# A change to a kernel

A Trainium2 kernel in raw Bass. Each change is traced through the code before it is run; then its result is given, and at the end why.

## The inputs

From the reference program:

~~~python
kernel_name = 'mk_flamingo_gated_d1_seqx_r4_e6a9f2'
~~~

The reference program's inputs, by name, type and shape:

~~~text
x: float32 [4, 512, 256]
ctx_1024: float32 [4, 1024, 256]
g_xattn: float32 [1]
g_ffn: float32 [1]
L0_xattn_cos: float32 [1024, 32]
L0_xattn_sin: float32 [1024, 32]
L0_xattn_ln_lat_g: float32 [256]
L0_xattn_ln_lat_b: float32 [256]
L0_xattn_ln_ctx_g: float32 [256]
L0_xattn_ln_ctx_b: float32 [256]
L0_xattn_Wq: float32 [256, 1024]
L0_xattn_Wkv: float32 [256, 2048]
L0_xattn_Wo: float32 [1024, 256]
L0_xattn_bo: float32 [256]
L0_ffn_w1: float32 [4, 256, 1024]
L0_ffn_b1: float32 [4, 1024]
L0_ffn_w2: float32 [4, 1024, 256]
L0_ffn_b2: float32 [4, 256]
L0_ffn_wr: float32 [256, 4]
L0_ffn_br: float32 [4]
~~~

## The kernel

This version passes the check below. Parts that the changes do not touch are left out, as marked.

~~~python
from contextlib import ExitStack
import concourse.bass as bass
from concourse import mybir
ALU = mybir.AluOpType
ACT = mybir.ActivationFunctionType
F32 = mybir.dt.float32
F32R = mybir.dt.float32r
EPS = 1e-5
CLIP = 11.0
EXP_LOW, EXP_HIGH = 1.6701700790245659e-05, 59874.14171519782
def flamingo_kernel(nc, x, ctx_in, g_xattn, g_ffn, cos, sin, lat_g, lat_b, ctx_g, ctx_b, w_q, w_kv, w_o, b_o,
                    w_1, b_1, w_2, b_2, w_r, b_r, out):
    P = 128
    B, N, D = x.shape
# ... lines 15 to 17 left out
    DH = 2 * HALF
    E, _, HID = w_1.shape
    KT = D // P
    UNITS = INNER // (4 * DH)
    UW = 4 * DH
    ST = S // P
    NT = N // P
# ... lines 25 to 27 left out
    PAIRS = 2 * UNITS
    MT = HID // P
    EARLY = (B - 1) * NT
    TS = 256
    SLOT_TILES = (2 * EARLY * P) // TS + E - 1
    JOBS = SLOT_TILES + E
    assert (P, KT, ST, NT, STEPS, DH, N) == (128, 2, 8, 4, ST, 64, 512)
    with ExitStack() as stack:
# ... lines 36 to 55 left out
        gb_sp = sb("gb_sp", [2, E * MT], F32R)
# ... lines 57 to 62 left out
        xacc = sb("xacc", [B * NT, D])
# ... lines 64 to 81 left out
        index = sb("index", [16])
# ... lines 83 to 85 left out
        route = sb("route", [2, EARLY], mybir.dt.int32)
        owner = sb("owner", [16], mybir.dt.int32)
        gate2 = sb("gate2", [2, EARLY])
        b1k = sb("b1k", [SLOT_TILES * MT])
        gbk = sb("gbk", [SLOT_TILES * MT])
# ... lines 91 to 101 left out
        b1t = sb("b1t", [E * MT])
        gb = sb("gb", [E * MT])
# ... lines 104 to 107 left out
        fgate = gates2[:, 3:4]
        f_logit = f_gates[:, 0:64].rearrange("p (t e) -> p t e", e=E)
        f_tmp = f_gates[:, 64:128].rearrange("p (t e) -> p t e", e=E)
        f_rank = f_gates[:, 128:192].rearrange("p (t e) -> p t e", e=E)
        f_gate = f_gates[:, 192:256].rearrange("p (t e) -> p t e", e=E)
        f_max = f_gates[:, 256:272]
        f_sum = f_gates[:, 272:288]
        f_inv = f_gates[:, 288:304]
# ... lines 116 to 120 left out
        csum = recip[:, 0:D]
        f_rows = lat_r[:]
        b2b = acc[:, 0, :].rearrange("p (e d) -> p e d", e=E)
# ... lines 124 to 175 left out
        l_tr = sem("l_tr")
# ... lines 177 to 205 left out
        o_ready = sem("o_ready")
# ... lines 207 to 230 left out
        ld_b2 = sem("ld_b2")
# ... lines 232 to 242 left out
        f_lout = sem("f_lout")
        f_chain = sem("f_chain")
        f_diff = sem("f_diff")
        f_exp = sem("f_exp")
# ... lines 247 to 259 left out
        y_out = sem("y_out")
        cs_mm = sem("cs_mm")
        cs_chain = sem("cs_chain")
        fin = sem("fin")
        stored = sem("stored")
# ... lines 265 to 270 left out
        def pair_no(b, p):
            return b * PAIRS + p
        QH = N // 2
# ... lines 274 to 280 left out
        def k_part(u, t, part):
            return kst[:, u % 2, :, part, t * P:(t + 1) * P]
        HALVES = 2 * B
        EH = EARLY // 2
        R_NORM, R_TURN = STEPS + 1, STEPS + 2
        R_RANK = R_TURN + EH + 1
        LATE_TILE = 4
# ... lines 288 to 291 left out
        def piece_of(piece, part):
            at = (piece // 2) * 4096 + part * 2048 + (piece % 2) * 1024
            return big[0][:, at:at + 1024]
# ... lines 295 to 307 left out
        def w_of(job, half, part):
            at = half * 4096 + part * 2048
            return big[job % 2][:, at:at + 2048]
        def attention(eng, before, step):
# ... lines 312 to 314 left out
            with eng.Fori(0, B - 1) as b:
# ... lines 316 to 318 left out
            for u in range(1, UNITS):
                for s in range(STEPS):
                    step(B - 1, u, s, True)
# ... lines 322 to 326 left out
        def next_pair(b, p):
            return (b, p + 1) if p + 1 < PAIRS else (b + 1, 0)
        block = stack.enter_context(nc.Block())
        @block.sync
        def _(sp):
            def bcast(v):
                return v.rearrange("(a n) -> a n", a=1).to_broadcast([P, v.shape[0]])
# ... lines 334 to 342 left out
            def load_wo(b, u, last):
# ... lines 344 to 347 left out
                for g in range(4):
                    half, h = g // 2, g % 2
                    at = h * DH + half * 32
                    sp.dma_start(w_raw[g * 32:(g + 1) * 32], w_o[u * UW:(u + 1) * UW, :].rearrange("(q p) n -> p q n", p=P)
                                 [at:at + 32]).then_inc(ld_wo, 16)
# ... lines 353 to 356 left out
            def before():
# ... lines 358 to 364 left out
                sp.dma_start(xacc[:, 0:NT, :], x[0].rearrange("(a p) d -> p a d", p=P)).then_inc(ld_x[0], 16)
# ... lines 366 to 378 left out
                for t in range(1, B):
                    sp.dma_start(xacc[:, t * NT:(t + 1) * NT, :], x[t].rearrange("(a p) d -> p a d", p=P)).then_inc(ld_x[1], 16)
            def step(b, u, s, last):
# ... lines 382 to 390 left out
                if last and i == STEPS:
                    sp.wait_ge(zeroed, 1)
                    sp.dma_start(xs_d[:].rearrange("(t p) d -> p t d", p=P),
                                 zeros.unsqueeze(1).to_broadcast([P, SLOT_TILES * TS // P, D])).then_inc(slots_clear, 16)
                if last and u == UNITS - 1:
# ... lines 396 to 398 left out
                    for piece, at in enumerate((1, 1, 4, 5)):
                        if s == at:
# ... lines 401 to 405 left out
            def load_piece(piece, e):
                sp.wait_ge(pv_done, (B - 1) * BS + BS - STEPS)
# ... lines 408 to 417 left out
            def load_weights(job):
# ... lines 419 to 425 left out
                for half in range(2):
                    if job == 1 and half == 0:
                        sp.wait_ge(p_ready, PIECES)
                    elif job < 3:
                        sp.wait_ge(den_ready if job == 2 else pv_done, B * (PAIRS if job == 2 else BS))
# ... lines 431 to 436 left out
                sp.dma_start(ys_d[k * TS:(k + 1) * TS, :].rearrange("(i p) d -> p i d", p=P),
                             y_st[:, k % 2, :].rearrange("p (i d) -> p i d", i=2)).then_inc(y_stored[k % 2], 16)
            attention(sp, before, step)
            load_weights(1)
            load_weights(2)
            sp.wait_ge(den_ready, B * PAIRS)
            sp.dma_start(b2b, b_2.rearrange("(a e) n -> a e n", a=1).to_broadcast([P, E, D])).then_inc(ld_b2, 16)
            for k in range(SLOT_TILES):
                if k:
                    store_slots(k - 1)
                    load_weights(k + 2)
                if k + 2 < SLOT_TILES:
                    load_slots(k + 2)
# ... lines 450 to 459 stand in the diff
            def ctx_scale(b, t):
                pool.wait_ge(c_ag, tile_no(b, t) + 1)
                g.tensor_tensor(c_rs[:, t % 4, 0:1], c_mv[:, t % 4, 1:2], eps[:, 0:1], ALU.add).then_inc(c_e1, 1)
                pool.wait_ge(c_e1, tile_no(b, t) + 1)
                g.tensor_tensor(c_rs[:, t % 4, 1:2], c_rs[:, t % 4, 0:1], mhalf[:, 0:1], ALU.pow).then_inc(c_rstd, 1)
            def lat_scale(b):
                pool.wait_ge(l_ag, b * NT + NT)
                v = l_mv[:, :, 1]
                e1, r, w, e2 = (l_rs[:, i, :] for i in range(4))
                n = [b * 6]
                def chain(ins):
                    n[0] = n[0] + 1
                    ins.then_inc(l_ch, 1)
                    pool.wait_ge(l_ch, n[0])
                chain(g.tensor_tensor(e1, v, eps[:, 0:NT], ALU.add))
                chain(g.tensor_tensor(r, e1, mhalf[:, 0:NT], ALU.pow))
                chain(g.tensor_tensor(w, r, r, ALU.mult))
                chain(g.tensor_tensor(w, w, v, ALU.mult))
                chain(g.tensor_tensor(w, w, eps[:, 0:NT], ALU.add))
                chain(g.tensor_tensor(e2, w, mhalf[:, 0:NT], ALU.pow))
                g.tensor_tensor(e1, e2, r, ALU.mult).then_inc(l_scale, 1)
            def wq_low(b, u):
                pool.wait_ge(wq_high, b * UNITS + u + 1)
                g.tensor_tensor(wq[:, 1], w_raw[:], wq[:, 0].bitcast(F32), ALU.subtract).then_inc(wq_ready, 1)
            def wo_low(b, u):
                pool.wait_ge(wo_high, b * UNITS + u + 1)
                g.tensor_tensor(wo[:, 1], w_raw[:], wo[:, 0].bitcast(F32), ALU.subtract).then_inc(wo_ready, 1)
            def rotate(b, u, t):
# ... lines 488 to 490 left out
                g.tensor_tensor(rot_s[:].rearrange("p (h a c) -> p h a c", h=4, a=2), kh[:, :, ::-1, :],
                                sinb[:, t].unsqueeze(1).to_broadcast([P, 4, 2, HALF]), ALU.mult).then_inc(rot2, 1)
                pool.wait_ge(rot1, n + 1)
                pool.wait_ge(rot2, n + 1)
                g.tensor_tensor(k_rot[:], rot_c[:], rot_s[:], ALU.add).then_inc(rot, 1)
            def rows_scale(lo, hi):
                pool.wait_ge(f_kept, hi // NT)
                n = hi - lo
                g.tensor_tensor(f_rs[:, 0, lo:hi], f_mv[:, lo:hi, 1], eps[:, 0:1].to_broadcast([P, n]), ALU.add).then_inc(f_eps, 1)
                pool.wait_ge(f_eps, 1 if lo == 0 else 2)
                g.tensor_tensor(f_rs[:, 1, lo:hi], f_rs[:, 0, lo:hi], mhalf[:, 0:1].to_broadcast([P, n]),
                                ALU.pow).then_inc(f_rstd, 1)
            def piece_low(piece):
                pool.wait_ge(p_high, piece + 1)
                g.tensor_tensor(piece_of(piece, 1), piece_raw(piece), piece_of(piece, 0).bitcast(F32),
                                ALU.subtract).then_inc(p_ready, 1)
            def scatter(n):
                j, r = (n // 2 + 4) % EARLY, n % 2
                if n == 0:
                    pool.wait_ge(r_routed, 1)
                    pool.wait_ge(slots_clear, 16)
                    pool.wait_ge(f_norm, EARLY)
                if n == 16:
                    pool.wait_ge(f_again, 4)
                g.indirect_dma_start(xs_d[:], bass.IndirectOffsetOnAxis(ap=route[:, r, j:j + 1], axis=0),
                                     x_row(j) if n < 16 else more[:, j, :], None,
                                     bounds_check=SLOT_TILES * TS - 1, oob_is_err=False).then_inc(scattered[n // 8], 16)
            def gather(n):
                if n == 0:
                    pool.wait_ge(y_stored[0], 16 * ((SLOT_TILES + 1) // 2))
                    pool.wait_ge(y_stored[1], 16 * (SLOT_TILES // 2))
                    pool.wait_ge(h_mm, SLOT_TILES * MT)
                j, r = n // 2, n % 2
                g.indirect_dma_start(y_row(n), None, ys_d[:],
                                     bass.IndirectOffsetOnAxis(ap=route[:, r, j:j + 1], axis=0),
                                     bounds_check=SLOT_TILES * TS - 1, oob_is_err=False).then_inc(gathered[n // 6], 16)
            def w_low(job, chunk):
                half, c = chunk // 4, chunk % 4
                cols = slice(c * 512, (c + 1) * 512)
                pool.wait_ge(w_high[half], (job - 1) * 4 + c + 1)
                low = g.tensor_tensor(w_of(job, half, 1)[:, cols], raw_of(job, half)[:, cols],
                                      w_of(job, half, 0)[:, cols].bitcast(F32), ALU.subtract)
                if c == 3:
                    low.then_inc(w_ready[half], 1)
            def before():
# ... lines 536 to 544 left out
                g.iota(index[:], pattern=[[1, 16]], base=0, channel_multiplier=0,
                       allow_small_or_imprecise_dtypes=True).then_inc(const2, 1)
                g.iota(spans[:], pattern=[[TS, 6]], base=0, channel_multiplier=0,
                       allow_small_or_imprecise_dtypes=True).then_inc(const2, 1)
                for t in range(SLOTS):
                    if t < ST:
                        ctx_scale(0, t)
                    if t == 3:
                        pool.wait_ge(const, 6)
                    if 0 <= t - 3 < ST:
                        rotate(0, 0, t - 3)
                    if t == 3:
                        lat_scale(0)
                    if t == 5:
                        wq_low(0, 0)
# ... lines 560 to 565 stand in the diff
                    wq_low(*next_unit(b, u))
                if s == 7:
                    wo_low(b, u)
                if not last and 0 <= i - SCALE < ST:
                    ctx_scale(b + 1, i - SCALE)
                if not last and i == L_NORM - 1:
                    lat_scale(b + 1)
                if last and i == STEPS:
# ... lines 574 to 587 stand in the diff
            attention(pool, before, step)
            for job in range(1, JOBS):
                for chunk in range(2 * 4):
# ... lines 591 to 599 stand in the diff
            def bcast(v):
                return v.rearrange("(a n) -> a n", a=1).to_broadcast([P, v.shape[0]])
            def k_split(b, u, t):
                act.wait_ge(k_tr, kv_no(b, u, t) + 1)
                a.activation(k_part(u, t, 0), tr[:, 0:UW].rearrange("p (j s) -> p j s", j=2), ACT.Copy).then_inc(k_out, 1)
            def kv_evac(b, u, t):
                act.wait_ge(kv_ready, kv_no(b, u, t) + 1)
                wait(act, rot, kv_no(b, u, t))
                a.activation(k_raw[:], kv[:, 0:UW], ACT.Copy).then_inc(kraw_out, 1)
                a.activation(val[:, u % 2, t, :], kv[:, UW:2 * UW], ACT.Copy).then_inc(kv_out, 1)
            def ctx_affine(b, t, bank, high=True):
                act.wait_ge(c_tr, tile_no(b, t) + 1)
                wait(act, c_ready, tile_no(b, t))
                for dst in ((ctx_t[:, 0, :, t * P:(t + 1) * P], c_aff) if high else (c_aff,)):
# ... lines 614 to 617 left out
            def lat_affine(b, hf, bank):
                act.wait_ge(l_tr, b * 2 + hf + 1)
# ... lines 620 to 648 left out
            def x_out(hf):
# ... lines 650 to 652 left out
                if hf >= EH:
                    if hf == EH:
                        act.wait_ge(wo_mm, B * UNITS * 2)
# ... lines 656 to 660 left out
            def w_round(job, chunk):
                half, c = chunk // 4, chunk % 4
                cols = slice(c * 512, (c + 1) * 512)
                if c == 0:
                    act.wait_ge(f_ldw[job % 2][half], 16 * ((job + 1) // 2))
                    if job > 1:
                        act.wait_ge((h_mm, y_mm)[half], (job - 1) * MT)
# ... lines 668 to 693 left out
            def step(b, u, s, last):
# ... lines 695 to 705 left out
                if c == 1 and not (is_first(b, u) and s == 1):
                    o_round(*((b, p - 1) if p else (b - 1, PAIRS - 1)))
# ... lines 708 to 718 left out
                if c == 1 and not (last and p == PAIRS - 1):
# ... lines 720 to 722 left out
                if last and i == R_RANK + 1:
                    act.wait_ge(f_diff, 1)
                    a.activation(f_tmp[:, 0:EARLY, :], f_logit[:, 0:EARLY, :], ACT.Exp).then_inc(f_exp, 1)
# ... lines 726 to 730 left out
            def gelu(n):
                job, m = n // MT, n % MT
# ... lines 733 to 735 left out
                at = n if routed else n - SLOT_TILES * MT
                bias = (b1k if routed else b1t)[:, at:at + 1]
                a.activation(h, h, ACT.Gelu, bias=bias).then_inc(h_act, 1)
            a.activation(gb[:], b1t[:], ACT.Gelu).then_inc(gb_done, 1)
            act.wait_ge(r_biased, 1)
            a.activation(gbk[:], b1k[:], ACT.Gelu).then_inc(gbk_done, 1)
            for n in range(JOBS * MT):
                job, m = n // MT, n % MT
                gelu(n)
                if job + 1 < JOBS:
                    w_round(job + 1, m)
                if n == 1:
                    o_round(B - 1, PAIRS - 1)
                if job + 1 < SLOT_TILES and m == 3:
# ... lines 750 to 756 stand in the diff
        def _(dve):
            v = nc.vector
            def ctx_stats(b, t):
                dve.wait_ge(ld_ctx[t % 4], b * (16 * ST // 4) + 16 * (t // 4 + 1))
                v.bn_stats(c_bn[:, t % 4, :], rows[:, t % 4, :]).then_inc(c_st, 1)
            def ctx_aggregate(b, t):
                v.bn_aggr(c_mv[:, t % 4, :], c_bn[:, t % 4, :]).then_inc(c_ag, 1)
            def ctx_norm(b, t):
                dve.wait_ge(c_rstd, tile_no(b, t) + 1)
                v.tensor_scalar(rows[:, t % 4, :], rows[:, t % 4, :], c_mv[:, t % 4, 0:1], c_rs[:, t % 4, 1:2],
                                ALU.subtract, ALU.mult).then_inc(c_norm, 1)
            def ctx_low(b, t):
                dve.wait_ge(c_affd, tile_no(b, t) + 1)
                v.tensor_tensor(ctx_t[:, 1, :, t * P:(t + 1) * P], c_aff[:], ctx_t[:, 0, :, t * P:(t + 1) * P].bitcast(F32),
                                ALU.subtract).then_inc(c_ready, 1)
            def ctx_split(t):
# ... lines 773 to 775 left out
                v.tensor_tensor(ctx_t[:, 1, :, t * P:(t + 1) * P], c_aff[:], ctx_t[:, 0, :, t * P:(t + 1) * P].bitcast(F32),
                                ALU.subtract).then_inc(c_ready, 1)
            def k_low(b, u, t):
                dve.wait_ge(k_out, kv_no(b, u, t) + 1)
                v.tensor_tensor(k_part(u, t, 1), tr[:, 0:UW].rearrange("p (j s) -> p j s", j=2),
                                k_part(u, t, 0).bitcast(F32), ALU.subtract).then_inc(k_ready, 1)
            def lat_stats(b, t):
                first = isinstance(b, int) and b == 0
                dve.wait_ge(ld_x[0 if first else 1], 16 if first else 16 * (B - 1))
                row = xacc[:, t, :] if isinstance(b, int) else xacc[:, bass.ds(b * NT + t, 1), :].rearrange("p a d -> p (a d)")
# ... lines 786 to 788 left out
            def lat_norm(b, t):
                dve.wait_ge(l_scale, b + 1)
                row = xacc[:, t, :] if isinstance(b, int) else xacc[:, bass.ds(b * NT + t, 1), :].rearrange("p a d -> p (a d)")
                v.tensor_scalar(lat_r[:, t, :], row, l_mv[:, t, 0:1], l_rs[:, 0, t:t + 1],
                                ALU.subtract, ALU.mult).then_inc(l_norm, 1)
            def lat_low(b, hf):
                dve.wait_ge(l_affd, b * 2 + hf + 1)
                sl = slice(hf * QH, (hf + 1) * QH)
                v.tensor_tensor(lat_t[:, 1, :, sl], l_aff[:], lat_t[:, 0, :, sl].bitcast(F32),
                                ALU.subtract).then_inc(l_ready, 1)
            def wkv_low(u):
                dve.wait_ge(wkv_h, u + 1)
                for w in range(2):
                    cols = slice(w * INNER + u * UW, w * INNER + (u + 1) * UW)
                    last = v.tensor_tensor(wkv[:, 1, :, cols], wkv_raw[:, u, :, w, :], wkv[:, 0, :, cols].bitcast(F32),
                                           ALU.subtract)
                last.then_inc(wkv_ready, 1)
            def rot_cos(b, u, t):
                wait(dve, k_tr, kv_no(b, u, t))
                dve.wait_ge(kv_out, kv_no(b, u, t) + 1)
                v.tensor_tensor(rot_c[:].rearrange("p (h c) -> p h c", h=8), kv[:, 0:UW].rearrange("p (h c) -> p h c", h=8),
                                cosb[:, t].unsqueeze(1).to_broadcast([P, 8, HALF]),
                                ALU.mult).then_inc(rot1, 1)
            def q_low(b, p):
                dve.wait_ge(q_high, pair_no(b, p) + 1)
                v.tensor_tensor(q_sp[:, p % 2, 1, :], mi[:], q_sp[:, p % 2, 0, :].bitcast(F32), ALU.subtract).then_inc(q_ready, 1)
# ... lines 815 to 818 left out
            def sums(b, u, s, i):
# ... lines 820 to 823 left out
                if c == 1:
                    wait(dve, den_ready, q)
                    v.tensor_tensor(acc[:, i, :], prob[:, 0, i, :], prob[:, 1, i, :], ALU.add).then_inc(summed[i], 1)
                else:
                    dve.wait_ge(summed[i], q * 3 + c - 1)
                    v.tensor_tensor(acc[:, i, :], acc[:, i, :], prob[:, s % 2, i, :], ALU.add).then_inc(summed[i], 1)
            def reciprocals(b, p):
# ... lines 831 to 834 left out
                for to in range(2):
                    for half in range(2):
                        last = v.reciprocal(rc[to * DH:(to + 1) * DH, half * 8:(half + 1) * 8],
# ... lines 838 to 840 left out
                v.transpose(recip[:], rc[:].unsqueeze(2).to_broadcast([P, N // 32, 32])).then_inc(rec_done, 1)
            def normalise(b, p):
                dve.wait_ge(pv_done, (pair_no(b, p) + 1) * CH)
                dve.wait_ge(rec_done, pair_no(b, p) + 1)
                v.tensor_tensor(recip[:], pv[:], recip[:], ALU.mult).then_inc(o_norm, 1)
            def o_low(b, p):
                dve.wait_ge(o_high, pair_no(b, p) + 1)
                v.tensor_tensor(o_sp[:, 1, p % 2, :], recip[:], o_sp[:, 0, p % 2, :].bitcast(F32),
                                ALU.subtract).then_inc(o_ready, 1)
            def residual(b, u, hf):
                dve.wait_ge(wo_mm, (b * UNITS + u) * 2 + hf + 1)
                if isinstance(b, int):
                    dst = xacc[:, b * NT + 2 * hf:b * NT + 2 * hf + 2, :]
                else:
                    dst = xacc[:, bass.ds(b * NT + 2 * hf, 2), :]
                v.scalar_tensor_tensor(dst, mi[:].rearrange("p (a d) -> p a d", a=2), tgate, dst,
                                       ALU.mult, ALU.add).then_inc(wo_out, 1)
            def before():
                for t in range(SLOTS):
# ... lines 860 to 869 left out
                    if t == 2:
                        dve.wait_ge(ld_rope, 16 * 2)
                        v.tensor_scalar(sinb[:, :, 0, :], sinb[:, :, 1, :], -1.0, None, ALU.mult).then_inc(const, 1)
# ... lines 873 to 890 left out
            def step(b, u, s, last):
# ... lines 892 to 895 left out
                last_pair = (b, p - 1) if p else (b - 1, PAIRS - 1)
                has_last = not (is_first(b, u) and s < CH)
                if c == 2 and not (last and p == PAIRS - 1):
# ... lines 899 to 931 left out
                if last and i == R_RANK + 2:
# ... lines 933 to 966 left out
                if last and i == R_RANK:
                    rank_gates(0, EARLY)
                if last and i == R_RANK + 2:
                    last_gates(0, EARLY)
                    route_done()
                if last and i == R_RANK + 3:
                    route_owners()
                if last and i == R_RANK + 4:
                    route_biases()
                if last and i == R_RANK + 7:
# ... lines 977 to 981 left out
            def rows_bias(j, first):
                if first == 0:
                    dve.wait_ge(ld_bo, 16)
                row = row_at(xacc, j)
                v.scalar_tensor_tensor(row, bo_b[:], tgate, row, ALU.mult, ALU.add).then_inc(f_bias, 1)
            def rows_stats(j, t):
                v.bn_stats(f_bn[:, t, :], row_at(xacc, j)).then_inc(f_stat, 1)
# ... lines 989 to 994 left out
            def rows_norm(hf):
                dve.wait_ge(f_rstd, 1 if hf < EH else 2)
                if hf == 0:
                    dve.wait_ge(c_tr, B * ST)
                if hf == EH + 1:
                    dve.wait_ge(f_tr, EH + 1)
                for i in range(2):
# ... lines 1002 to 1005 left out
                    v.tensor_scalar(dst, xacc[:, j, :], f_mv[:, j, 0:1], f_rs[:, 1, j:j + 1],
                                    ALU.subtract, ALU.mult).then_inc(f_norm, 1)
            def rows_again():
                dve.wait_ge(scattered[0], 16 * 8)
                for j in range(4):
                    v.tensor_scalar(more[:, j, :], xacc[:, j, :], f_mv[:, j, 0:1], f_rs[:, 1, j:j + 1],
                                    ALU.subtract, ALU.mult).then_inc(f_again, 1)
            def logits(hf, src):
                dve.wait_ge(f_lmm, hf + 1)
                v.tensor_tensor(f_logit[:, 2 * hf:2 * hf + 2, :], src.rearrange("p (t e) -> p t e", e=E),
                                brb[:].unsqueeze(1).to_broadcast([P, 2, E]), ALU.add).then_inc(f_lout, 1)
            n_chain = [0]
            def chain(ins):
# ... lines 1019 to 1032 stand in the diff
                            ins = v.tensor_tensor(to[:, :, e0:e1], lg[:, :, j:j + 1].to_broadcast([P, R, e1 - e0]),
                                                  lg[:, :, e0:e1], op)
                    chain(ins)
                    if j:
# ... lines 1037 to 1052 stand in the diff
                before_me = tr[:, UW:UW + EARLY * E].rearrange("p (t e) -> p t e", e=E)
                totals = tr[:, UW + EARLY * E:UW + 2 * EARLY * E].rearrange("p (t e) -> p e t", e=E)
                chain(v.tensor_reduce(r_num, totals, mybir.AxisListType.X, ALU.add))
                chain(v.tensor_tensor(r_over, r_num.unsqueeze(2).to_broadcast([P, E, 6]),
                                      spans[:].unsqueeze(1).to_broadcast([P, E, 6]), ALU.is_gt))
                chain(v.tensor_reduce(r_tiles, r_over, mybir.AxisListType.X, ALU.add))
                chain(v.tensor_scalar(r_base[:, 0:1], r_tiles[:, 0:1], 0.0, None, ALU.mult))
                for e in range(1, E):
                    chain(v.tensor_tensor(r_base[:, e:e + 1], r_base[:, e - 1:e], r_tiles[:, e - 1:e], ALU.add))
                v.scalar_tensor_tensor(r_pos, r_base.unsqueeze(1).to_broadcast([P, EARLY, E]), float(TS), before_me,
                                       ALU.mult, ALU.add).then_inc(r_read, 1)
            def route_done():
                dve.wait_ge(r_read, 1)
                rank, gate = f_rank[:, 0:EARLY, :], f_gate[:, 0:EARLY, :]
                v.scalar_tensor_tensor(r_sel[:, 0], rank, 0.0, r_pos, ALU.is_equal, ALU.mult)
                chain(v.scalar_tensor_tensor(r_sel[:, 1], rank, 1.0, r_pos, ALU.is_equal, ALU.mult))
                chain(v.tensor_reduce(r_slot, r_sel, mybir.AxisListType.X, ALU.add))
                v.tensor_copy(route[:], r_slot).then_inc(r_routed, 1)
                v.scalar_tensor_tensor(r_sel[:, 0], rank, 0.0, gate, ALU.is_equal, ALU.mult)
                chain(v.scalar_tensor_tensor(r_sel[:, 1], rank, 1.0, gate, ALU.is_equal, ALU.mult))
                chain(v.tensor_reduce(gate2[:], r_sel, mybir.AxisListType.X, ALU.add))
            def route_owners():
                chain(v.tensor_tensor(r_after, index[:, 0:SLOT_TILES].unsqueeze(2).to_broadcast([P, SLOT_TILES, E - 1]),
                                      r_base[:, 1:E].unsqueeze(1).to_broadcast([P, SLOT_TILES, E - 1]), ALU.is_ge))
                chain(v.tensor_reduce(r_owner, r_after, mybir.AxisListType.X, ALU.add))
                v.tensor_copy(owner[:, 0:SLOT_TILES], r_owner).then_inc(r_owned, 1)
            def route_biases():
                b1e = b1t[:].rearrange("p (e m) -> p e m", e=E)
                for e in range(E):
                    ins = v.scalar_tensor_tensor(r_bias[:, e], r_owner.unsqueeze(2).to_broadcast([P, SLOT_TILES, MT]), float(e),
                                                 b1e[:, e].unsqueeze(1).to_broadcast([P, SLOT_TILES, MT]),
                                                 ALU.is_equal, ALU.mult)
                chain(ins)
                v.tensor_reduce(b1k[:].rearrange("p (k m) -> p k m", m=MT), r_bias.rearrange("p e k m -> p k m e"),
                                mybir.AxisListType.X, ALU.add).then_inc(r_biased, 1)
            def slots_low(k):
                dve.wait_ge(s_high, k + 1)
                v.tensor_tensor(x_k[:, k % 2, 1], tr[:].rearrange("p (k n) -> p k n", k=KT), x_k[:, k % 2, 0].bitcast(F32),
                                ALU.subtract).then_inc(s_ready, 1)
            attention(dve, before, step)
            def x_low(hf):
                dve.wait_ge(f_raw, hf + 1)
# ... lines 1095 to 1105 stand in the diff
                v.tensor_copy(gb_sp[:, 0, :], gb[:]).then_inc(gbh, 1)
                dve.wait_ge(gbh, 1)
                v.tensor_tensor(gb_sp[:, 1, :], gb[:], gb_sp[:, 0, :].bitcast(F32), ALU.subtract).then_inc(gb_ready, 1)
            def biases(e):
                dve.wait_ge(cs_mm, e + 1)
                ins = v.tensor_tensor(csum, yb[(e + 1) % 2][0][:, 0:D], csum, ALU.add)
                ins.then_inc(cs_out, 1)
                dve.wait_ge(cs_out, e + 1)
                if e == E - 1:
                    chain(v.tensor_scalar(csum, csum, fgate, None, ALU.mult))
            def hidden(n):
                dve.wait_ge(h_act, n + 1)
                wait(dve, y_mm, n - 3)
                routed = n // MT < SLOT_TILES
                w = TS if routed else N
                at = n if routed else n - SLOT_TILES * MT
                c = (gbk if routed else gb)[:, at:at + 1]
                src, dst = hb[n % 4][:, 0:w], hid_sp[:, n % 4]
                v.tensor_scalar(dst[:, 0, 0:w], src, c, None, ALU.subtract).then_inc(h_high, 1)
                dve.wait_ge(h_high, n + 1)
                v.scalar_tensor_tensor(dst[:, 1, 0:w], src, c, dst[:, 0, 0:w].bitcast(F32),
                                       ALU.subtract, ALU.subtract).then_inc(h_ready, 1)
            def copy_slots(k):
                dve.wait_ge(y_mm, (k + 1) * MT)
                wait(dve, y_stored[k % 2], 16 * (k // 2))
# ... lines 1131 to 1136 stand in the diff
                                           ALU.mult, ALU.add).then_inc(y_out, 1)
            def collect(j):
                if j % 3 == 0:
                    dve.wait_ge(gathered[j // 3], 16 * 6)
                for r in range(2):
                    row = xacc[:, j, :]
                    v.scalar_tensor_tensor(row, y_row(2 * j + r), gate2[:, r, j:j + 1], row, ALU.mult, ALU.add).then_inc(y_took, 1)
# ... lines 1144 to 1152 stand in the diff
                hidden(n)
                if n == 0:
                    reciprocals(B - 1, PAIRS - 1)
                    normalise(B - 1, PAIRS - 1)
                if n == 2:
                    o_low(B - 1, PAIRS - 1)
                if n in (7, 10):
                    residual(B - 1, UNITS - 1, (n - 7) // 3)
                if job + 1 < SLOT_TILES and m == 3:
                    slots_low(job + 1)
                if m == 2 and 1 <= job <= SLOT_TILES:
                    copy_slots(job - 1)
                if job == 1 and m >= 4:
                    dve.wait_ge(wo_out, B * UNITS * 2)
                    rows_stats(EARLY + m - 4, m - 4)
                    dve.wait_ge(f_stat, EARLY + m - 3)
                    rows_aggregate(m - 4)
                    if m == MT - 1:
                        rows_keep(B - 1)
                if job in (LATE_TILE - 1, LATE_TILE) and m == 5:
                    rows_norm(EH + job - LATE_TILE + 1)
                if job in (LATE_TILE, LATE_TILE + 1) and m == 6:
# ... lines 1175 to 1201 stand in the diff
            def three(dst, lhs, rhs, start, stop, **kw):
                mm(dst, lhs(0), rhs(0), start=start, stop=False, **kw)
                mm(dst, lhs(0), rhs(1), start=False, stop=False, **kw)
                return mm(dst, lhs(1), rhs(0), start=False, stop=stop, **kw)
            def ctx_turn(b, t, bank):
                pe.wait_ge(c_norm, tile_no(b, t) + 1)
                for k in range(KT):
                    last = nc.tensor.transpose(bank[:, k * P:(k + 1) * P], rows[:, t % 4, k * P:(k + 1) * P], ident[:])
                last.then_inc(c_tr, 1)
            def lat_turn(b, hf, bank):
                pe.wait_ge(l_norm, b * NT + 2 * hf + 2)
                for i in range(2):
                    for k in range(KT):
                        last = nc.tensor.transpose(bank[:, k * QH + i * P:k * QH + (i + 1) * P],
                                                   lat_r[:, 2 * hf + i, k * P:(k + 1) * P], ident[:])
                last.then_inc(l_tr, 1)
# ... lines 1218 to 1251 left out
            def values(b, u, s):
# ... lines 1253 to 1255 left out
                for i in range(2):
                    pe.wait_ge(clamped[i], step_no(b, u, s) + 1)
                    for g in range(4):
                        half, h = g // 2, g % 2
                        at = (2 * j + h) * DH + half * 32
                        last = mm(pv[g * 32:(g + 1) * 32, :], val[:, u % 2, 2 * c + i, at:at + 32],
                                  prob[:, s % 2, i, h * N:(h + 1) * N], start=c == 0 and i == 0, stop=c == CH - 1 and i == 1)
                last.then_inc(pv_done, 1)
            def denominators(b, p):
                for i in range(2):
                    pe.wait_ge(summed[i], (pair_no(b, p) + 1) * 3)
                    for g in range(4):
                        half, h = g // 2, g % 2
                        at = h * N + half * QH
                        last = mm(mi[g * 32:(g + 1) * 32, 0:QH], ones[:, 0:32], acc[:, i, at:at + QH],
                                  start=i == 0, stop=i == 1)
                last.then_inc(den_ready, 1)
            def project(b, u, hf):
                pe.wait_ge(o_ready, pair_no(b, 2 * u + 1) + 1)
# ... lines 1275 to 1296 left out
            def count_slots():
                pe.wait_ge(r_masked, 1)
                pe.wait_ge(const2, 3)
                at = UW + EARLY * E
                mm(tr[:, UW:at], tri[:], r_mask, start=True, stop=False)
                for t in range(EARLY - 1):
                    left = EARLY - 1 - t
                    mm(tr[:, UW + (t + 1) * E:at].rearrange("p (t e) -> p t e", e=E), ones[:],
                       r_mask[:, t:t + 1, :].to_broadcast([P, left, E]), start=False, stop=t == EARLY - 2)
                mm(tr[:, at:at + EARLY * E], ones[:], r_mask, start=True, stop=True).then_inc(r_count, 1)
            def router(hf, bank, at):
                pe.wait_ge(f_raw, hf + 1)
                for i in range(2):
                    for k in range(KT):
                        last = mm(bank[:, (at + i) * E:(at + i + 1) * E], xt_raw[:, k, i * P:(i + 1) * P], wrt[:, k, :],
# ... lines 1312 to 1331 left out
            def step(b, u, s, last):
# ... lines 1333 to 1341 left out
                if last and i == R_RANK:
                    pe.wait_ge(f_lout, EH)
                if last and i == R_RANK + 3:
# ... lines 1345 to 1355 left out
                if c == 0 and not (is_first(b, u) and s == 0):
                    pe.wait_ge(q_ready, pair_no(b, p) + 1)
                    wait(pe, wo_out, (b * UNITS + u) * 2 - (2 if s == 0 else 0))
                    denominators(*((b, p - 1) if p else (b - 1, PAIRS - 1)))
# ... lines 1360 to 1363 left out
                if c == 1 and not (last and p == PAIRS - 1):
# ... lines 1365 to 1374 left out
                if last and R_TURN <= i < R_TURN + EH:
                    pe.wait_ge(k_ready, kv_no(nb, nu, s - 1) + 1 if s else kv_no(b, u, ST - 1) + 1)
                    wait(pe, f_lout, i - R_TURN)
                    x_turn(i - R_TURN)
                if last and i == R_RANK + 1:
                    pe.wait_ge(k_ready, kv_no(nb, nu, s - 1) + 1)
                    count_slots()
                if last and i == BS - 1:
                    pe.wait_ge(k_ready, B * BS)
                    slots_turn(0)
            attention(pe, before, step)
            values(B - 1, UNITS - 1, STEPS - 1)
            w1v = [big[i][:, 0:4096].rearrange("p (l k n) -> p l k n", l=2, k=KT) for i in range(2)]
            w2v = [big[i][:, 4096:8192].rearrange("p (l m n) -> p l m n", l=2, m=MT) for i in range(2)]
            def hidden(n):
                job, m = n // MT, n % MT
# ... lines 1391 to 1398 left out
                if n == 3:
                    pe.wait_ge(o_norm, B * PAIRS)
# ... lines 1401 to 1405 left out
            def outputs(n):
                job, m = n // MT, n % MT
                e = job - SLOT_TILES
                pe.wait_ge(h_ready, n + 1)
                if m == 0:
# ... lines 1411 to 1414 left out
                    elif e == 0:
                        pe.wait_ge(f_lout, HALVES)
                        pe.wait_ge(s_ready, SLOT_TILES)
                    else:
                        pe.wait_ge(cs_out, e)
                        if e > 1:
                            pe.wait_ge(y_out, (e - 1) * NT)
                for i in range(2 if e < 0 else NT):
                    bank = yb[1][job % 2] if e < 0 else yb[e % 2][i // 2]
                    last = three(bank[:, (i % 2) * D:(i % 2 + 1) * D],
                                 lambda l: hid_sp[:, n % 4, l, i * P:(i + 1) * P],
                                 lambda l: w2v[job % 2][:, l, m, :], m == 0 and i % 2 == 0, m == MT - 1 and i % 2 == 1,
                                 skip_group_check=True)
                last.then_inc(y_mm, 1)
            def biases(e):
# ... lines 1430 to 1432 left out
                else:
                    pe.wait_ge(y_out, e * NT)
                for m in range(MT):
                    last = three(yb[(e + 1) % 2][0][:, 0:D],
                                 lambda l: gb_sp[:, l, e * MT + m:e * MT + m + 1].to_broadcast([P, P]),
                                 lambda l: w2v[(SLOT_TILES + e) % 2][:, l, m, :], m == 0, m == MT - 1)
                last.then_inc(cs_mm, 1)
            denominators(B - 1, PAIRS - 1)
# ... lines 1441 to 1443 left out
            for n in range(JOBS * MT):
                job, m = n // MT, n % MT
                outputs(n)
                if n + 3 < JOBS * MT:
                    hidden(n + 3)
                if job + 1 < SLOT_TILES and m == 0:
                    if job > LATE_TILE:
                        pe.wait_ge(f_xready, min(job - LATE_TILE, 2))
                    pe.wait_ge(s_ready, job + 1)
                    slots_turn(job + 1)
                if n == 5:
                    project(B - 1, UNITS - 1, 0)
                if n == 8:
                    pe.wait_ge(wo_out, B * UNITS * 2 - 1)
                    project(B - 1, UNITS - 1, 1)
                if job in (LATE_TILE, LATE_TILE + 1) and m == 3:
                    pe.wait_ge(s_ready, job + 2)
                    x_turn(EH + job - LATE_TILE)
                if job in (LATE_TILE, LATE_TILE + 1) and m == 6:
                    pe.wait_ge(wo_out, B * UNITS * 2)
# ... lines 1464 to 1470 stand in the diff
          "L0_ffn_w1", "L0_ffn_b1", "L0_ffn_w2", "L0_ffn_b2", "L0_ffn_wr", "L0_ffn_br"]
def kernel(**inputs):
    import numpy as np
    import concourse.bacc as bacc
    from concourse.bass_utils import run_bass_kernel_spmd
    nc = bacc.Bacc("TRN2", target_bir_lowering=False, num_devices=1)
    arrays, args = {}, []
    for name in INPUTS:
        value = np.ascontiguousarray(inputs[name])
        arrays[f"in_{name}"] = value
        args.append(nc.dram_tensor(f"in_{name}", value.shape, mybir.dt.from_np(value.dtype), kind="ExternalInput").ap())
    shape = inputs["x"].shape
    args.append(nc.dram_tensor("out", shape, F32, kind="ExternalOutput").ap())
    flamingo_kernel(nc, *args)
    return run_bass_kernel_spmd(nc, [arrays], core_ids=[0]).results[0]["out"]
~~~

## The check

Each version is built for the chip and then run in the instruction-level simulator with its race detector on. The run must end, and the outputs must be finite and agree with the reference within bounds. A version can fail by a data race, a semaphore race, a deadlock, NaN or inf, wrong values, a read of memory that it has not written, or a refusal by the build. The simulator fills memory that was never written with NaN and refuses most reads of bytes that still belong to an earlier tile.

## Change 1, to the kernel above

~~~diff
--- before.py
+++ after.py
@@ -450,10 +450,13 @@
             store_slots(SLOT_TILES - 1)
             load_weights(JOBS - 2)
             load_weights(JOBS - 1)
-            for t in range(NT):
+            for t in range(B - 1):
                 sp.wait_ge(fin, t + 1)
                 sp.dma_start(out[t].rearrange("(a p) d -> p a d", p=P), xacc[:, t * NT:(t + 1) * NT, :]).then_inc(stored, 16)
-            sp.wait_ge(stored, 16 * NT)
+            for i in range(NT):
+                sp.wait_ge(y_out, (E - 1) * NT + i + 1)
+                sp.dma_start(out[B - 1][i * P:(i + 1) * P, :], xacc[:, EARLY + i, :]).then_inc(stored, 16)
+            sp.wait_ge(stored, 16 * (B - 1 + NT))
         @block.gpsimd
         def _(pool):
             g = nc.gpsimd
@@ -560,6 +563,9 @@
             def step(b, u, s, last):
                 i = u * STEPS + s
                 make = not (last and u == UNITS - 1)
+                if last and R_RANK + 3 <= i < R_RANK + 7:
+                    for n in range(2):
+                        scatter((i - R_RANK - 3) * 2 + n)
                 if make:
                     rotate(*next_unit(b, u), s)
                 if s == 3 and make:
@@ -574,14 +580,9 @@
                     pool.wait_ge(c_ready, B * ST)
                     g.memset(zeros, 0.0).then_inc(zeroed, 1)
                     rows_scale(0, EARLY)
-                if last and R_RANK + 3 <= i < R_RANK + 7:
-                    for n in range(3):
-                        scatter((i - R_RANK - 3) * 3 + n)
-                if last and i == R_RANK + 7:
-                    for n in range(12, 16):
-                        scatter(n)
-                if last and i == R_RANK + 8:
-                    for n in range(16, 2 * EARLY):
+                if last and R_RANK + 7 <= i < R_RANK + 10:
+                    lo, hi = ((8, 14), (14, 20), (20, 24))[i - R_RANK - 7]
+                    for n in range(lo, hi):
                         scatter(n)
                 if last and u == UNITS - 1 and PIECE <= s < PIECE + PIECES:
                     piece_low(s - PIECE)
@@ -591,9 +592,9 @@
                     w_low(job, chunk)
                     if job == 3 and chunk == 0:
                         rows_scale(EARLY, B * NT)
-                if SLOT_TILES < job < JOBS - 1:
-                    for n in range(EARLY):
-                        gather((job - SLOT_TILES - 1) * EARLY + n)
+                    if SLOT_TILES < job and chunk == 3:
+                        for n in range(8):
+                            gather((job - SLOT_TILES - 1) * 8 + n)
         @block.scalar
         def _(act):
             a = nc.scalar
@@ -750,7 +751,7 @@
                     slots_round(job + 1)
                 if job in (LATE_TILE, LATE_TILE + 1) and m == 6:
                     x_out(EH + job - LATE_TILE)
-                if job == LATE_TILE + 3 and m == 0:
+                if job == LATE_TILE + 4 and m == 4:
                     act.wait_ge(f_diff, 2)
                     a.activation(f_tmp[:, EARLY:, :], f_logit[:, EARLY:, :], ACT.Exp).then_inc(f_exp, 1)
         @block.vector
@@ -1019,14 +1020,15 @@
                 n_chain[0] += 1
                 ins.then_inc(f_chain, 1)
                 dve.wait_ge(f_chain, n_chain[0])
-            def rank_gates(lo, hi):
+            def rank_gates(lo, hi, part=None):
                 R = hi - lo
                 lg, rank, more = f_logit[:, lo:hi, :], f_rank[:, lo:hi, :], f_tmp[:, lo:hi, :]
-                dve.wait_ge(f_lout, hi // 2)
-                if lo == 0:
-                    dve.wait_ge(l_tr, 2 * B)
-                chain(v.tensor_reduce(f_max[:, lo:hi], lg, mybir.AxisListType.X, ALU.max))
-                for j in range(E):
+                if part in (None, 0):
+                    dve.wait_ge(f_lout, hi // 2)
+                    if lo == 0:
+                        dve.wait_ge(l_tr, 2 * B)
+                    chain(v.tensor_reduce(f_max[:, lo:hi], lg, mybir.AxisListType.X, ALU.max))
+                for j in range(E) if part is None else range(part, part + 1):
                     to = rank if j == 0 else more
                     for e0, e1, op in ((0, j + 1, ALU.is_gt), (j + 1, E, ALU.is_ge)):
                         if e1 > e0:
@@ -1037,16 +1039,19 @@
                         chain(v.tensor_tensor(rank, rank, more, ALU.add))
                 if lo == 0:
                     v.tensor_scalar(r_mask, rank, 2.0, None, ALU.is_lt).then_inc(r_masked, 1)
-                v.tensor_tensor(lg, lg, f_max[:, lo:hi].unsqueeze(2).to_broadcast([P, R, E]), ALU.subtract).then_inc(f_diff, 1)
-            def last_gates(lo, hi):
+                if part in (None, E - 1):
+                    v.tensor_tensor(lg, lg, f_max[:, lo:hi].unsqueeze(2).to_broadcast([P, R, E]), ALU.subtract).then_inc(f_diff, 1)
+            def last_gates(lo, hi, part=None):
                 R = hi - lo
-                dve.wait_ge(f_exp, 1 if lo == 0 else 2)
                 rank, gate = f_rank[:, lo:hi, :], f_gate[:, lo:hi, :]
-                chain(v.scalar_tensor_tensor(gate, rank, 2.0, f_tmp[:, lo:hi, :], ALU.is_lt, ALU.mult))
-                chain(v.tensor_reduce(f_sum[:, lo:hi], gate, mybir.AxisListType.X, ALU.add))
-                chain(v.reciprocal(f_inv[:, lo:hi], f_sum[:, lo:hi]))
-                chain(v.scalar_tensor_tensor(gate, gate, fgate, f_inv[:, lo:hi].unsqueeze(2).to_broadcast([P, R, E]),
-                                             ALU.mult, ALU.mult))
+                if part in (None, 0):
+                    dve.wait_ge(f_exp, 1 if lo == 0 else 2)
+                    chain(v.scalar_tensor_tensor(gate, rank, 2.0, f_tmp[:, lo:hi, :], ALU.is_lt, ALU.mult))
+                    chain(v.tensor_reduce(f_sum[:, lo:hi], gate, mybir.AxisListType.X, ALU.add))
+                if part in (None, 1):
+                    chain(v.reciprocal(f_inv[:, lo:hi], f_sum[:, lo:hi]))
+                    chain(v.scalar_tensor_tensor(gate, gate, fgate, f_inv[:, lo:hi].unsqueeze(2).to_broadcast([P, R, E]),
+                                                 ALU.mult, ALU.mult))
             def route_slots():
                 dve.wait_ge(r_count, 1)
                 dve.wait_ge(const2, 3)
@@ -1095,11 +1100,12 @@
                 sl = slice((hf - EH) * QH, (hf - EH + 1) * QH)
                 v.tensor_tensor(x_t[:, 1, :, sl], tr[:].rearrange("p (k n) -> p k n", k=KT), x_t[:, 0, :, sl].bitcast(F32),
                                 ALU.subtract).then_inc(f_xready, 1)
-            def b2_sum():
-                dve.wait_ge(ld_b2, 16)
-                dve.wait_ge(o_ready, B * PAIRS)
-                chain(v.tensor_tensor(csum, b2b[:, 0, :], b2b[:, 1, :], ALU.add))
-                for e in range(2, E):
+            def b2_sum(e):
+                if e == 0:
+                    dve.wait_ge(ld_b2, 16)
+                    dve.wait_ge(o_ready, B * PAIRS)
+                    chain(v.tensor_tensor(csum, b2b[:, 0, :], b2b[:, 1, :], ALU.add))
+                else:
                     chain(v.tensor_tensor(csum, csum, b2b[:, e, :], ALU.add))
             def gelu_b1():
                 dve.wait_ge(gb_done, 1)
@@ -1131,6 +1137,8 @@
                 v.tensor_copy(y_st[:, k % 2, :], yb[1][k % 2]).then_inc(y_copied, 1)
             def combine(e):
                 dve.wait_ge(y_mm, (SLOT_TILES + e + 1) * MT)
+                if e == E - 1:
+                    dve.wait_ge(fin, B)
                 for i in range(NT):
                     row, gate = xacc[:, EARLY + i, :], f_gate[:, EARLY + i, e:e + 1]
                     v.scalar_tensor_tensor(row, yb[e % 2][i // 2][:, (i % 2) * D:(i % 2 + 1) * D], gate, row,
@@ -1144,9 +1152,10 @@
                     dve.wait_ge(y_took, 2 * j + r + 1)
             def finish(t):
                 if t == B - 1:
-                    dve.wait_ge(y_out, E * NT)
+                    dve.wait_ge(y_out, (E - 1) * NT)
                 dst = xacc[:, t * NT:(t + 1) * NT, :]
                 v.tensor_tensor(dst, dst, csum.unsqueeze(1).to_broadcast([P, NT, D]), ALU.add).then_inc(fin, 1)
+            COLLECT = [4, 6, 7] + [MT + m for m in (0, 1, 3, 4, 6, 7)] + [2 * MT + m for m in (0, 1, 2)]
             dve.wait_ge(gbk_done, 1)
             for n in range(JOBS * MT):
                 job, m = n // MT, n % MT
@@ -1175,27 +1184,27 @@
                     x_low(EH + job - LATE_TILE)
                 if job in (LATE_TILE + 1, LATE_TILE + 2) and m == 1:
                     logits(EH + job - LATE_TILE - 1, mi[:, 0:2 * E])
-                if job == LATE_TILE + 2 and m == 4:
-                    rank_gates(EARLY, B * NT)
-                if job == LATE_TILE + 3 and m == 4:
-                    last_gates(EARLY, B * NT)
-                if job == LATE_TILE + 4 and m == 4:
-                    b2_sum()
-                if job == LATE_TILE + 5 and m == 4:
+                if job in (LATE_TILE + 2, LATE_TILE + 3) and m in (1, 5):
+                    rank_gates(EARLY, B * NT, (job - LATE_TILE - 2) * 2 + m // 5)
+                if job == LATE_TILE + 5 and m in (0, 5):
+                    last_gates(EARLY, B * NT, m // 5)
+                if job == LATE_TILE + 6 and m in (0, 4, 6):
+                    b2_sum((0, 0, 0, 0, 2, 0, 3)[m])
+                if job == LATE_TILE + 7 and m == 5:
                     gelu_b1()
                 e = job - SLOT_TILES
                 if e > 0 and m == 2:
                     combine(e - 1)
-                if e >= 0 and m == 5:
+                if 0 <= e < E - 1 and m == 5 or e == E - 1 and m == 3:
                     biases(e)
-                if e in (1, 2) and m in (3, 6, 7):
-                    j = (e - 1) * 6 + (0, 0, 0, 0, 0, 0, 2, 4)[m]
-                    collect(j)
-                    collect(j + 1)
-                if e == E - 1 and m in (5, 6, 7):
-                    finish(m - 5)
+                at = (e - 1) * MT + m
+                if at in COLLECT:
+                    collect(COLLECT.index(at))
+                if e == E - 1 and m in (4, 5, 6):
+                    finish(m - 4)
+                if e == E - 1 and m == 7:
+                    finish(B - 1)
             combine(E - 1)
-            finish(B - 1)
         @block.tensor
         def _(pe):
             mm = nc.tensor.matmul
@@ -1464,7 +1473,7 @@
                     if job > LATE_TILE:
                         pe.wait_ge(f_lout, HALVES - 1)
                     router(EH + job - LATE_TILE, mi, 0)
-                if job >= SLOT_TILES and m == 3:
+                if SLOT_TILES <= job < JOBS - 1 and m == 3 or job == JOBS - 1 and m == 0:
                     biases(job - SLOT_TILES)
 INPUTS = ["x", "ctx_1024", "g_xattn", "g_ffn", "L0_xattn_cos", "L0_xattn_sin", "L0_xattn_ln_lat_g", "L0_xattn_ln_lat_b",
           "L0_xattn_ln_ctx_g", "L0_xattn_ln_ctx_b", "L0_xattn_Wq", "L0_xattn_Wkv", "L0_xattn_Wo", "L0_xattn_bo",
~~~

### Trace

1. Hunks in order. Constants that follow from printed values: NT = 4, EARLY = 12 with B = 4, E = 4 (16 tiles in 64 columns of `f_gates`), SLOT_TILES = 12 + 3 = 15, JOBS = 19, MT = 8, STEPS = 8, EH = 6, R_RANK = 17.
 - SP tail: `fin`, `y_out`, `stored`, `xacc`, `out`; the last batch is stored tile by tile.
 - Pool `step`: scatters moved ahead of `rotate` and regrouped; `scattered`, `route`.
 - Pool job loop: 8 gathers after chunk 3 of jobs 16, 17, 18; `gathered`, `y_row`.
 - ACT: late Exp moved to job 8, m 4; `f_diff`, `f_exp`, `f_tmp`.
 - DVE `rank_gates`/`last_gates`: split into parts; `f_chain`.
 - DVE `b2_sum(e)`: split; `csum`.
 - DVE `combine`: waits `fin >= B` for e = 3; `finish(3)` needs only `y_out >= 12`.
 - DVE schedule: new places for these (`combine` keeps its own) and `COLLECT`.
 - PE: `biases(3)` moves to job 18, m 0.

2. SP tail. The first loop covers t = 0, 1, 2 and waits `fin` 1, 2, 3. The second waits `y_out` at 12 + i + 1 = 13..16. Does 13 imply that `csum` is in the row? `combine(3)` runs `dve.wait_ge(fin, B)` before its first row, and fin = 4 needs `finish(3)`. So increment 13 follows both additions. Row i is not written after its increment 13 + i; later rows occupy other bytes. VectorE is strict FIFO by the Trainium skill's PSUM page, and one engine alone increments `y_out`. The final wait is 16·(3 + 4) = 112 and seven DMAs are issued. `out[3][i*128:(i+1)*128, :]` and `xacc[:, 12+i, :]` are both 128 × 256.

3. `finish` before `combine(3)`. Is `csum` final? DVE `biases(3)` runs at job 18, m 3: it waits `cs_mm >= 4`, adds, waits `cs_out`, and ends with `chain(... csum, csum, fgate ...)`, which waits for completion. `finish(0..2)` at m 4..6 and `finish(3)` at m 7 follow. `finish(3)` waits `y_out >= 12`, i.e. `combine(0..2)`; `combine(2)` was issued at m 2. The sum per row is unchanged apart from its order.

4. PE `biases(3)` at n = 144. It waits `y_out >= e * NT` = 12, which needs DVE `combine(2)` at DVE n = 146. Is this a cycle? Before this wait PE has issued `outputs(144)` and `hidden(147)`, since `hidden(n + 3)` stands earlier in the iteration. DVE `hidden(146)` needs `h_act` 147 and `y_mm` 143; both come from work already issued, ACT's gelu included. `combine(2)` needs `y_mm` 18·8 = 144, reached by `outputs(143)`. DVE `hidden(147)` needs `y_mm` 144 too. No cycle.
 The target is `yb[0][0]`, last read by `combine(2)`; the `y_out` wait orders it. The open group of e = 3 is in `yb[1]`, another bank tile. Its operand `w2v[0]` is the one that `outputs(144)` reads just before on the same queue.

5. `b2_sum`. The tuple at m = 0, 4, 6 gives e = 0, 2, 3: b2b rows 0 + 1, then 2, then 3, each chained, all in job 10. The first use of `csum` in DVE `biases(0)` is at job 15. `gelu_b1` at job 11 still precedes PE `biases(0)` in job 15; its own wait is in lines left out, but DVE reaches job 11 without needing that PE work.

6. Late gating. Jobs 6 and 7, m 1 and 5 give parts 0, 1, 2, 3. Does part 0 meet its input? `logits(7)` stands earlier in the same iteration (job 6, m 1), raising `f_lout` to 8; its `f_lmm` comes from `router(7)` at PE job 5, m 6. `f_max` is in part 0 only. Part j computes comparison j and, for j > 0, adds it to `rank` through `chain`. Subtraction from `lg` happens only in part 3, so no comparison sees shifted logits. `f_diff` = 2 at DVE job 7, m 5; ACT waits for it at job 8, m 4 and writes `f_tmp[:, 12:]`, whose last DVE read was chained earlier. `last_gates` at job 9, m 0 waits `f_exp >= 2`; m 5 // 5 = 1 does the reciprocal and scaling. `combine(0)` at job 16 reads the gates later. The early calls with `part=None` execute every statement in the former order. `n_chain` is counted in program order, so the chain counts stay consistent.

7. Scatters. Steps 20..23 issue n = 0..7, two each; 24: 8..13; 25: 14..19; 26: 20..23. All 24 occur once. `scattered[n // 8]` still receives eight each. Can moving them before `rotate` deadlock? `scatter(0)` at step 20 waits `r_routed`, from DVE step 19. PE `count_slots` at step 18 waits `k_ready` for tile s − 1 = 1, rotated by Pool in step 17. ACT `kv_evac` waits only for rotations of earlier tiles (`wait(act, rot, kv_no(b, u, t))`). The printed dependencies of step 19 therefore do not require Pool's rotation in step 20. Some placements inside those steps are left out.
 `rows_again` waits `scattered[0] >= 128`; n 0..7 are issued by Pool step 23. n = 16 waits `f_again` 4 at step 25, as before. Sources for n < 16 are j = 4..11 and then `more` for j = 0..3; unchanged. Readers waiting on full totals only wait a step longer.

8. Gathers. n = (job − 16)·8 + 0..7: 0..7, 8..15, 16..23. `gather(0)` now blocks Pool before `w_low(16, 4)`. It needs the store of slot tile 14: DVE `copy_slots(14)` at n = 122 and SP `store_slots(14)`, ahead of loads 17 and 18. PE up to n = 119 gives `y_mm` 120; `outputs(128)` is the first to need job 16's half 1. `w_ready[0]` is raised at c = 3 before the gathers. No cycle.
 Could `y_row` still be in use at this earlier time? The n = 0 waits cover all stores and `h_mm >= 120`. The definition of `y_row` is left out; no printed line shows another user after those waits.

9. Collects. `COLLECT` = 4, 6, 7, 8, 9, 11, 12, 14, 15, 16, 17, 18: twelve values for j = 0..11. j = 0 at job 16, m 4 needs n 0..5, issued in job 16. j = 3 at job 17, m 0 needs n 6..11, of which 8..11 are issued after `w_low(17, 3)`; ACT's `w_round(17, 3)` is at n = 131, before DVE n = 136.
 j = 6 at job 17, m 4 needs n 12..17, so it needs Pool's job 18 chunk 3. Is that too late? `w_round(18, 3)` is issued by ACT at n = 139, and DVE n = 140 waits `h_act` 141, which comes after it. `w_round(18, 0)` needs `h_mm` 136, reached by `hidden(135)` at PE n = 132. Pool's preceding `w_low(17, 4..7)` needs ACT rounds at n = 132..135. None waits on DVE past n = 140. j = 9 at job 18, m 0 uses gathers 18..23 of the same batch. Collect 11 ends at m 2 with `y_took` 24, before `finish(0)` at m 4.

10. Weighing. No fault was reached. The riskiest new accesses are the per-tile stores of the last batch and the `yb[0][0]` write at job 18, m 0; `dve.wait_ge(fin, B)` with the `y_out` waits closes the former, and `pe.wait_ge(y_out, e * NT)` the latter. The residual doubt is the unprinted `y_row` placement and some step positions. The forecast is a pass.

Verdict before the run: it passes the check (chance of passing: 86 in 100).

### Result

The version passed the check. It also gave the right result on a Trainium2 chip.

## Why change 1 passed

A near version deadlocked:

~~~text
DeadlockException: Deadlock detected!
simulate(): machine quiescent with 56 timeline(s) still parked — deadlock:
  core 0 I-10450: parked on SemWait { wait: SyncWait { sync_type: semaphore, id: 235, ant_name: Some("h_ready"), wait_mode: sem_ge_imm, wait_value: Some(50), wait_reg: None }, receive_overhead_ns: 29 }
  core 0 I-10468
~~~

From that version to this one:

~~~diff
--- before.py
+++ after.py
@@ -1185,5 +1185,5 @@
                 if job in (LATE_TILE + 1, LATE_TILE + 2) and m == 1:
                     logits(EH + job - LATE_TILE - 1, mi[:, 0:2 * E])
-                if job in (LATE_TILE + 2, LATE_TILE + 3) and m in (0, 5):
+                if job in (LATE_TILE + 2, LATE_TILE + 3) and m in (1, 5):
                     rank_gates(EARLY, B * NT, (job - LATE_TILE - 2) * 2 + m // 5)
                 if job == LATE_TILE + 5 and m in (0, 5):
~~~

The easiest place to break was part 0 of the late `rank_gates`. With `hi` = 16 it waits `dve.wait_ge(f_lout, hi // 2)`, i.e. 8. `logits(0..5)` give six increments and the late calls at jobs 5 and 6, m 1, give the seventh and eighth, all from this same DVE queue. The eighth is `logits(7)` at job 6, m 1.

`m in (1, 5)` puts part 0 in that same trip. The `logits` lines stand above it, so DVE issues the increment before it waits. `1 // 5` is still 0, so the part numbers stay 0, 1, 2, 3.

The near version had `m in (0, 5)`. At job 6, m 0 (n = 48) DVE waited for `f_lout` 8 with at most 7 possible; the missing increment stood behind the wait in its own program. `hidden(48)` had already run, so `h_ready` stopped at 49. The message shows a wait for `h_ready` 50, which is likely PE's `outputs(49)`: `pe.wait_ge(h_ready, n + 1)`.

The deciding rule comes from the code: an engine's own program cannot pass a wait whose increment it issues later. The message fits that place exactly. The passing run and the chip run show the placement at m 1 completes.

The trace in hindsight. The forecast was right. Step 6 decided it: it noted that `logits(7)` "stands earlier in the same iteration (job 6, m 1), raising `f_lout` to 8". Step 10 named the last stores and the `yb[0][0]` write as riskiest, while the near run broke at the place step 6 had closed. Step 8 rested on the left-out definition of `y_row`, step 5 on the left-out wait of PE `biases(0)` (the waits of `gelu_b1` itself are printed), and step 7 on left-out placements inside the steps. The result settles for this version that these left-out parts let the run end with right values, in the simulator and on the chip run reported.

To carry over. When a block with a semaphore wait is split and moved to new trips of one engine's unrolled loop, recount the increments that the same engine issues before the new place, down to the statement order inside the trip.
